# A change to a kernel

A Trainium2 kernel in Tile for eight cores. Each change is traced through the code before it is run; then its result is given, and at the end why.

## The inputs

From the reference program:

~~~python
kernel_name = 'mk_cond_seq_d2_seqx_r4_4821d2'
~~~

The reference program's inputs, by name, type and shape, before any split over the cores:

~~~text
x: bfloat16 [8, 512, 256]
cond_256: bfloat16 [8, 64]
L0_cond_norm_w: bfloat16 [256, 64]
L0_cond_up_w: bfloat16 [2048, 256]
L0_cond_down_w: bfloat16 [256, 1024]
L1_cond_attn_gamma_w: bfloat16 [256, 64]
L1_cond_attn_beta_w: bfloat16 [256, 64]
L1_cond_W_q: bfloat16 [256, 256]
L1_cond_W_k: bfloat16 [256, 256]
L1_cond_W_v: bfloat16 [256, 256]
L1_cond_W_o: bfloat16 [256, 256]
L1_cond_attn_alpha_w: bfloat16 [256, 64]
L1_cond_ffn_gamma_w: bfloat16 [256, 64]
L1_cond_ffn_beta_w: bfloat16 [256, 64]
L1_cond_gate_w: bfloat16 [1024, 256]
L1_cond_hidden_w: bfloat16 [1024, 256]
L1_cond_out_w: bfloat16 [256, 1024]
L1_cond_out_b: bfloat16 [256]
L1_cond_ffn_alpha_w: bfloat16 [256, 64]
~~~

## The kernel

This version passes the check below. Parts that the changes do not touch are left out, as marked.

~~~python
import concourse.tile as tile
from concourse import mybir
from concourse.masks import make_identity
from concourse.libnrt import PhysicalAddress, logical_to_physical_core_id
from concourse.replica_groups import get_dma_mask_from_physical
F32 = mybir.dt.float32
BF16 = mybir.dt.bfloat16
FP16 = mybir.dt.float16
ALU = mybir.AluOpType
ACT = mybir.ActivationFunctionType
AX = mybir.AxisListType
CORES = ("core_a", "core_b", "hbm")
P = 128
NT = 4
D = 256
EPS = 1e-6
SAFE = -1.0
STARTS = [
    4000, 4800, 4000, 4400, 5400, 5680, 4335, 4668, 5002, 5472, 5202, 8843, 8040, 10390, 10993, 11193, 11720, 13263, 12820, 14120, 13803, 14660, 15130,
    14073, 14930, 15460, 16360, 17780, 17980, 18080, 0, 550, 11160, 10600, 4000, 14120, 6800, 8600, 15920, 5942, 6982, 6880, 7837, 10053, 11063, 8022,
    7502, 9670, 9090, 10653, 11263, 12533, 6462, 8542, 7460, 10250, 17440, 18180, 18910, 13253, 21580, 17980, 23830, 24610, 25680, 26410, 7500, 8507,
    9983, 9062, 9870, 10830, 11863, 12663, 13603, 14013, 14460, 13920, 15200, 15470, 16230, 17030, 17430, 18380, 18980, 19720, 20320, 20600, 21320, 22420,
    23170, 23480, 24500, 25250, 25030, 25760, 26480, 27030, 26750, 27230, 24100, 24570, 11830, 10790, 12550, 11510, 13673, 14860, 16160, 16830, 17040,
    17720, 17830, 18100, 19380, 20380, 20780, 21180, 21820, 23080, 23680, 23960, 24840, 25560, 26240, 26590, 29345, 30130, 27480, 28210, 30547, 29143,
    28920, 30000, 27210, 27680, 12733, 11310, 19140, 18560, 19980, 20450, 21180, 21380, 21660, 21450, 22960, 23230, 23700, 25710, 26110, 26510, 27530,
    28200, 28740, 29480, 30560, 33480, 34095, 33835, 34560, 35290, 36555, 37285, 38215, 38015, 38085, 38645, 35190, 35890, 19860, 19340, 20700, 20120,
    21480, 25080, 26680, 26950, 27230, 26950, 28540, 28810, 29343, 30240, 30640, 32035, 32635, 33165, 33705, 33985, 34605, 38180, 38790, 38530, 39475,
    40205, 41565, 42295, 43225, 43025, 43655, 43095, 43090, 43560, 28540, 29943, 30817, 30747, 31227, 30887, 31057, 31567, 31737, 31397, 38695, 39050,
    43625, 43975, 32700, 33505, 39580, 45605, 51885, 46705, 44505, 21730, 22220, 22760, 23430, 23100, 22560, 23700, 24300, 24500, 24950, 26910, 27430,
    27930, 28130, 28400, 41005, 44415, 28010, 28690, 30140, 28275, 29170, 31935, 29080, 29650, 33115, 29875, 30610, 31305, 31670, 32465, 33995, 32435,
    32945, 33630, 38430, 38990, 40270, 38945, 39470, 41100, 31040, 31505, 34095, 31405, 31985, 34460, 32850, 33425, 35825, 33215, 33905, 35090, 33730,
    34395, 36455, 34195, 34875, 35725, 35460, 35925, 37450, 35925, 36405, 37350, 39210, 39950, 41000, 40005, 40470, 41465, 40470, 40950, 42890, 40735,
    41430, 42990, 41200, 41910, 44100, 42095, 42560, 44565, 42360, 43040, 44465, 42625, 43520, 44665, 36190, 36885, 38080, 37085, 37550, 38330, 37550,
    38030, 38845, 37815, 38510, 40370, 43360, 44000, 45030, 43775, 44480, 45425, 44200, 44960, 46055, 44765, 45440, 46155, 47135, 47840, 48540, 47560,
    48320, 49175, 48075, 48800, 49805, 48640, 49280, 50375, 49275, 49760, 50475, 49540, 50240, 51185, 49960, 50720, 52985, 50575, 51200, 54230, 50920,
    51680, 52620, 51560, 52160, 53350, 52090, 52640, 53450, 53085, 53600, 54595, 53550, 54080, 55225, 53815, 54560, 55590, 54330, 55040, 56750, 54960,
    55520, 56850, 45160, 45920, 47875, 45640, 46400, 48440, 46255, 46880, 47975, 46600, 47360, 48340, 55690, 56480, 57215, 56220, 57440, 58210, 56485,
    56960, 58110, 57315, 57920, 58725, 58310, 58880, 59625, 58825, 59360, 60040, 59090, 59840, 60785, 59725, 60320, 61150, 60140, 60800, 62775, 60520,
    61280, 62045, 61250, 61760, 62675, 61515, 62240, 62920, 41000, 44965, 45265, 45905, 46255, 46865, 47335, 47950, 48575, 48855, 49475, 50225, 50835,
    50575, 47875, 51295, 52355, 53120, 53800, 51825, 52720, 54980, 54695, 55325, 56000, 56680, 60885, 61780, 62245, 63065, 63595, 66425, 68105, 46455,
    46755, 47400, 47750, 48905, 49375, 49845, 50385, 50665, 52985, 54080, 54460, 54720, 51185, 57580, 57845, 58400, 59125, 55955, 56950, 59915, 62145,
    62410, 62875, 63870, 64730, 65265, 65805, 66625, 67685, 68825, 70065, 57340, 57640, 58575, 58925, 59355, 60535, 61005, 61545, 61825, 62445, 64275,
    64990, 64730, 69365, 67155, 67420, 68015, 69165, 68365, 68630, 69955, 65530, 65795, 66405, 67085, 66060, 66325, 67875, 71235, 71765, 73055, 73595,
    63220, 63520, 64125, 64530, 64995, 65465, 66005, 66605, 66885, 67605, 68215, 68565, 68565, 67405, 69645, 69910, 70375, 71055, 70705, 70970, 71435,
    72375, 70175, 70440, 70905, 71715, 69115, 69380, 69845, 72715, 73255, 73785, 74515, 75055, 70175,
]
class Buf:
    def __init__(self, kind, make):
        self.kind, self.make, self.ap = kind, make, None
        self.writers, self.users, self.free_order = [], [], False
    def __getitem__(self, k):
        return self.ap[k]
class Op:
    __slots__ = ("eng", "dur", "fn", "deps", "bufs", "prio", "start", "end", "left", "kind", "after")
class Plan:
    LOOK, CROSS, SAME = 0.3, 0.2, {"PE": 0.0, "DVE": 0.13, "ACT": 0.2, "POOL": 0.1, "X": 0.0}
    def __init__(self, slots, fill):
        self.ops, self.slots, self.fill = [], slots, fill
    def op(self, eng, dur, fn, r=(), w=(), prio=0, kind="", at=0.0):
        o = Op()
        o.eng, o.dur, o.fn, o.prio, o.kind, o.after = eng, dur, fn, prio, kind, at
        deps = []
        for b in r:
            deps += b.writers
        for b in w:
            if not b.free_order:
                deps += [x for x in b.writers if x.eng == "PE"]
        o.deps = list(dict.fromkeys(deps))
        for b in w:
            b.writers.append(o)
        o.bufs = list(dict.fromkeys(list(r) + list(w)))
        for b in o.bufs:
            b.users.append(o)
        self.ops.append(o)
        return o
    def hold(self, b):
        self.early = b
        self.taken = {b.kind: [b]}
    def place(self, starts):
        assert len(starts) == len(self.ops)
        for o, t in zip(self.ops, starts):
            o.start = t / 1000
            o.end = o.start + o.dur
    def emit(self):
        order = sorted(self.ops, key=lambda o: (o.start, ("PE", "ACT", "DVE", "POOL", "X").index(o.eng)))
        pe_t = min(o.start for o in order if o.eng == "PE")
        for o in order:
            if o.eng == "PE":
                gap = o.start - pe_t
                if self.fill and gap > 0.25:
                    self.fill(gap)
                pe_t = o.end
            for b in o.bufs:
                if b.ap is None:
                    b.ap = b.make()
            o.fn()
def input_shard_spec():
    return {"x": (CORES, None, None), "cond_256": (CORES, None)}
def kernel(tc, ins, outs):
    nc = tc.nc
    V, S, G, T = nc.vector, nc.scalar, nc.gpsimd, nc.tensor
    PSUM = tile.bass.MemoryType.PSUM
    from contextlib import ExitStack
    with ExitStack() as es:
        cp = es.enter_context(tc.tile_pool(name="const", bufs=1))
        wk = es.enter_context(tc.tile_pool(name="work", bufs=2))
        misc = es.enter_context(tc.tile_pool(name="misc", bufs=2, space=PSUM))
        accp = es.enter_context(tc.tile_pool(name="acc", bufs=1, space=PSUM))
        ups = ExitStack()
        upp = ups.enter_context(tc.tile_pool(name="upp", bufs=4, space=PSUM))
        bigp = []
        def big_tile(shape, name, tag="b", dt=F32):
            if not bigp:
                ups.close()
                bigp.append(es.enter_context(tc.tile_pool(name="big", bufs=1, space=PSUM)))
            return bigp[0].tile(shape, dt, name=name, tag=tag, bufs=3 if tag == "b" else 1)
        xin = ins["x"][0]
        xT = cp.tile([P, 2, 512], BF16, name="xT")
# ... lines 119 to 121 left out
        condb = cp.tile([P, 64], BF16, name="condb")
        S.dma_start(out=condb[:], in_=ins["cond_256"][0, :].partition_broadcast(P))
        cw = cp.tile([P, 14, 64], BF16, name="cw")
        S.dma_start(out=cw[:, 0:2, :], in_=ins[names[0]].rearrange("(t p) c -> p t c", p=P))
        x = cp.tile([P, NT, D], BF16, name="x")
        G.dma_start(out=x[:], in_=xin.rearrange("(t p) d -> p t d", p=P))
        dnN = cp.tile([P, 2, 1024], BF16, name="dnN")
        for i, n in list(enumerate(names))[1:3]:
            G.dma_start(out=cw[:, 2 * i:2 * i + 2, :], in_=ins[n].rearrange("(t p) c -> p t c", p=P))
        outb = cp.tile([P, 2], BF16, name="outb")
        upT = [cp.tile([P, 2, 512], BF16, name=f"upT{i}") for i in range(4)]
# ... lines 133 to 137 left out
        for n in ("W_q", "W_k", "W_v"):
            w = cp.tile([P, 2, D], BF16, name=n)
            nc.sync.dma_start_transpose(out=w[:], in_=ins["L1_cond_" + n][:, :])
            wqkv.append(w)
        woT = cp.tile([P, 2, D], BF16, name="woT")
        nc.sync.dma_start_transpose(out=woT[:], in_=ins["L1_cond_W_o"][:, :])
        gaT = cp.tile([P, 2, 1024], BF16, name="gaT")
        nc.sync.dma_start_transpose(out=gaT[:], in_=ins["L1_cond_gate_w"][:, :])
        hiT = cp.tile([P, 2, 1024], BF16, name="hiT")
        nc.sync.dma_start_transpose(out=hiT[:], in_=ins["L1_cond_hidden_w"][:, :])
        ouT = cp.tile([P, 8, D], BF16, name="ouT")
# ... lines 149 to 153 left out
        E = mybir.EngineType
        es2.enter_context(tc.manual_schedule(engines={E.PE, E.Activation, E.DVE, E.Pool}))
        es2 = es.enter_context(ExitStack())
        E = mybir.EngineType
        es2.enter_context(tc.manual_schedule(engines={E.PE, E.Activation, E.DVE, E.Pool}))
        def ct(shape, dt, name):
            t_ = cp.tile(shape, dt, name=name)
            return Buf(None, lambda: t_)
        def sb(shape, dt, name, bufs):
            slots[name] = bufs
            return lambda: Buf(name, lambda: wk.tile(shape, dt, name=name, bufs=bufs))
        slots = {"m": 2, "b": 3, "Oa": 1, "Ob": 1, "Oc": 1, "u": 4}
        def ps(pool, tag, shape, dt, name):
            return Buf(tag, lambda: pool.tile(shape, dt, name=name, tag=tag))
        wz = cp.tile([P, 512], BF16, name="wz")
        V.memset(wz[:], 0.0)
        wps = misc.tile([P, 512], F32, name="wps", tag="m")
        for i in range(58):
            T.matmul(wps[:, 0:P], wz[:, 0:P], wz[:, 0:P], start=True, stop=True)
        gel = cp.tile([P, 1], BF16, name="gel")
        S.activation(gel[:], wz[:, 0:1], ACT.Gelu)
        nhalf = cp.tile([P, NT], F32, name="nhalf")
        V.memset(nhalf[:], -0.5)
        onesb = cp.tile([P, P], BF16, name="onesb")
        V.memset(onesb[:], 1.0)
        onesf = cp.tile([P, P], F32, name="onesf")
        V.memset(onesf[:], 1.0)
        onesh = cp.tile([P, P], FP16, name="onesh")
        V.memset(onesh[:], 1.0)
        cneg = cp.tile([P, P], FP16, name="cneg")
        V.memset(cneg[:], -1536.0)
        wqp = []
        for i in range(2):
            wp = cp.tile([P, 2, 16, 32], BF16, name=f"wqp{i}")
            wqp.append(wp)
        idb = cp.tile([P, P], BF16, name="idb")
        make_identity(nc, idb[:])
        idh = cp.tile([P, P], FP16, name="idh")
        G.tensor_copy(idh[:], idb[:])
        vv = cp.tile([P, NT, 16, 17], BF16, name="vv")
        state = {"bank": None, "open": False, "wide": False}
        def fill(gap):
            if state["bank"] is None:
                return
            lo = 0 if state["wide"] else 400
            for _ in range(min(int(gap / (0.3 if lo == 0 else 0.1)), 24)):
                T.matmul(state["bank"][:, lo:512], wz[:, 0:P], wz[:, 0:512 - lo], start=not state["open"], stop=not state["open"], skip_group_check=True)
        pl = Plan(slots, fill)
        op = pl.op
        CV = {}
        cprod = cp.tile([P, 14, 64], F32, name="cprod")
        cv = cp.tile([P, 14], F32, name="cv")
        gmt = cp.tile([P, 4], F32, name="gm")
        def cond_vec(lo, hi, at, prio):
            b1, b2 = Buf(None, lambda: 0), Buf(None, lambda: 0)
            n = (hi - lo) * 64
            op("DVE", 0.07 + n / 960, lambda: V.tensor_tensor(cprod[:, lo:hi, :], cw[:, lo:hi, :], condb[:].unsqueeze(1).to_broadcast([P, hi - lo, 64]), ALU.mult), w=[b1], at=at, prio=prio)
            op("DVE", 0.07 + n / 960, lambda: V.tensor_reduce(cv[:, lo:hi], cprod[:, lo:hi, :], AX.X, ALU.add), r=[b1], w=[b2], prio=prio)
            return b2
        A_ALPHA = 22.0
        A_X, A_C, A_UP, A_DN, A_W, A_FF = 4.0, 4.2, (5.2, 6.3, 8.7, 9.6), 7.8, (10.6, 11.1, 11.5, 12.2), (14.8, 16.8, 18.9)
        rstd_m = sb([P, 1], F32, "rsm", 4)
        def rstd(ss, out, prio, n=1):
            ms = rstd_m() if n == 1 else ct([P, n], F32, "msx")
            op("POOL", 0.18, lambda: G.tensor_scalar(ms[:], ss[:], D * EPS, 0.0, ALU.add, ALU.add), r=[ss], w=[ms], prio=prio)
            op("POOL", 0.52 if n == 1 else 1.0, lambda: G.tensor_tensor(out[:], ms[:], nhalf[:, 0:n], ALU.pow), r=[ms], w=[out], prio=prio)
        ssx = ct([P, NT], F32, "ssx")
# ... lines 221 to 230 left out
        nsc, xsT = ct([P, 2], F32, "nsc"), ct([P, 2, NT * P], BF16, "xsT")
        op("DVE", 0.07, lambda: V.tensor_scalar(nsc[:], cv[:, 0:2], 1.0, 16.0, ALU.add, ALU.mult), r=[cb0], w=[nsc], prio=-1)
        for c in range(2):
            op("DVE", 0.27, lambda c=c: V.tensor_scalar(xsT[:, c, :], xT[:, c, :], nsc[:, c:c + 1], None, ALU.mult), r=[nsc], w=[xsT], prio=-1)
        wab, mw, sw = ct([P, 2], F32, "wab"), ct([P, 1], F32, "mw"), ct([P, 1], F32, "sw")
        wq0, wqT, wsum, wcol = ct([P, 8 * D], FP16, "wq0"), ct([P, 8, D], FP16, "wqT"), ct([P, 2, P], FP16, "wsum"), ct([P, 2], F32, "wcol")
        wq1 = cp.tile([P, 8 * D], FP16, name="wq1")
        aj = ct([P, 1024], BF16, "aj")
        op("DVE", 1.14, lambda: V.tensor_reduce(wab[:, 0:1], dnN[:, 0, :], AX.X, ALU.add, apply_absolute_value=True), w=[wab], at=A_DN, prio=0.2)
        op("ACT", 1.05, lambda: S.activation(aj[:], dnN[:, 1, :], ACT.Abs, accum_out=wab[:, 1:2]), w=[wab, aj], at=A_DN, prio=0.2)
        mwp = ps(misc, "m", [P, 1], F32, "mwp")
        def mw_mm():
            for i in range(2):
                T.matmul(mwp[:], onesf[:], wab[:, i:i + 1], start=(i == 0), stop=(i == 1))
# ... lines 245 to 248 left out
        for i in range(2):
            hs = slice(1024 * i, 1024 * i + 1024)
            op("POOL", 1.1, lambda i=i, hs=hs: G.tensor_scalar(wq0[:, hs], dnN[:, i, :], sw[:], 1536.0, ALU.mult, ALU.add), r=[sw], w=[wq0], prio=0.2)
            op("DVE", 0.34, lambda hs=hs: V.tensor_scalar(wq1[:, hs], wq0[:, hs], 1535.0, 1537.0, ALU.max, ALU.min), r=[wq0], w=[wcb[i]], prio=0.3)
        for g in range(2):
            wtp = ps(misc, "m", [P, 4, D], FP16, "wtp") if g else ps(accp, "Ob", [P, 4, D], FP16, "wtp")
            def wtr(i, g=g, wtp=wtp):
                for f in range(4):
                    T.transpose(wtp[:, f, i * P:(i + 1) * P], wq1[:, 1024 * i + (4 * g + f) * P:1024 * i + (4 * g + f + 1) * P], idh[:])
# ... lines 258 to 260 left out
            if g:
                op("DVE", 0.7, lambda wv=wv: V.tensor_scalar(*wv(), -1536.0, None, ALU.add), r=[wtp], w=[wqT], prio=0.45)
            else:
                op("ACT", 0.95, lambda wv=wv: S.activation(*wv(), ACT.Copy, bias=-1536.0), r=[wtp], w=[wqT], prio=0.3)
        wsp = ps(misc, "m", [P, 2], F32, "wsp")
        def wsum_mm():
            for i in range(2):
                for f in range(8):
                    T.matmul(wsp[:, i:i + 1], wqT[:, f, i * P:(i + 1) * P], onesh[:, 0:1], start=(f == 0), stop=(f == 7))
# ... lines 270 to 284 left out
        def alpha(prio):
# ... lines 286 to 289 left out
            for c in range(2):
                op("DVE", 0.17, lambda c=c: V.tensor_scalar(dg[:, c, :], idb[:], cv[:, 6 + c:7 + c], None, ALU.mult), r=[cb], w=[dg], prio=prio)
                op("DVE", 0.17, lambda c=c: V.tensor_scalar(dg[:, 2 + c, :], idb[:], cv[:, 12 + c:13 + c], 0.5, ALU.mult, ALU.mult), r=[cb], w=[dg], prio=prio)
                op("DVE", 0.17, lambda c=c: V.tensor_scalar(dg[:, 4 + c, :], idb[:], ab[:, c:c + 1], None, ALU.mult), r=[ab], w=[dg], prio=prio)
            for i in range(3):
                rp = ps(misc, "m", [P, D], F32, "rp")
                def mm(i=i, rp=rp):
                    for c in range(2):
                        T.matmul(rp[:, c * P:(c + 1) * P], onesb[:], dg[:, 2 * i + c, :], start=True, stop=True)
# ... lines 299 to 308 left out
        ges, hm = [], Buf(None, lambda: 0)
        def up(t, half, via_act):
            ug, uv = (ps(upp, "u", [P, 512], F32, n) for n in ("ug", "uv"))
            h = hb[t]
            def mm(u, g):
                for k in range(2):
                    T.matmul(u[:], xsT[:, k, t * P:(t + 1) * P], upT[2 * half + g][:, k, :], start=(k == 0), stop=(k == 1))
            for g, u in enumerate((ug, uv)):
                op("PE", 0.52, lambda g=g, u=u: mm(u, g), r=[xsT], w=[u], at=A_UP[2 * half + g], prio=2 + t)
            ge = gemk()
            gk = Buf(None, lambda: 0)
            ges.append(gk)
            op("ACT", 0.58, lambda: S.activation(ge[:], ug[:], ACT.Gelu, scale=rx[:, t:t + 1]), r=[ug, rx], w=[ge, gk], prio=0)
            hs = slice(half * 512, (half + 1) * 512)
            if via_act:
                va = vamk()
# ... lines 325 to 330 left out
        def absmax0(t):
            m0, a0 = am0mk(), am0mk()
            amax0[t] = a0
            op("DVE", 0.6, lambda: V.tensor_reduce(m0[:], hb[t][:, 0:512], AX.X, ALU.max, apply_absolute_value=True), r=[hb[t]], w=[m0], prio=2.5 + t if t else 0.6)
            op("DVE", 0.07, lambda: V.tensor_scalar(a0[:], m0[:], 1e-5, None, ALU.max), r=[m0], w=[a0], prio=2.5 + t if t else 0.6)
        sqmk, ssmk, rmk, hnmk, hTmk = sb([P, D], BF16, "sqn", 3), sb([P, 1], F32, "ssn", 4), sb([P, 1], F32, "rn", 4), sb([P, D], BF16, "hn", 3), sb([P, 2, P], BF16, "hT", 4)
        def norm_T(xt, xb_, gi, gbuf, bcol, act, prio, bank=None, spare=None):
# ... lines 338 to 345 left out
            else:
                op("POOL", 0.45, lambda: G.tensor_scalar(hn[:], xt(), r[:], 0.0, ALU.mult, ALU.add), r=[xb_, r], w=[hn], prio=prio)
            ob_ = [bank] if bank else []
            tp = Buf(None, lambda: bank.ap[:, 272:400].bitcast(BF16).rearrange("p (a b) -> p a b", a=2)) if bank else spare([P, 2, P], BF16, "tpn")
            def tr():
                for c in range(2):
                    T.transpose(tp[:, c, :], hn[:, c * P:(c + 1) * P], idb[:])
            op("PE", 0.15, tr, r=[hn] + ob_, w=[tp], prio=prio)
            def ev(c, a):
                if a:
                    S.activation(hT[:, c, :], tp[:, c, :], ACT.Identity, scale=gmt[:, gi + c:gi + c + 1], bias=cv[:, bcol + c:bcol + c + 1])
                else:
                    V.tensor_scalar(hT[:, c, :], tp[:, c, :], gmt[:, gi + c:gi + c + 1], cv[:, bcol + c:bcol + c + 1], ALU.mult, ALU.add)
            for c in range(2):
                a = act and (c == 1 or 1 < prio < 5)
                op("ACT" if a else "DVE", 0.35 if a else 0.26, lambda c=c, a=a: ev(c, a), r=[tp, gbuf] + ob_, w=[hT], prio=prio)
            return hT
        x1 = [ct([P, D], F32, f"x1_{t}") for t in range(NT)]
        qT = [ct([P, 4, 4, P], BF16, f"qT{t}") for t in range(NT)]
        vz = Buf(None, lambda: 0)
        op("POOL", 1.0, lambda: G.memset(vv[:], 1.0), w=[vz], prio=9, at=4.0)
        qz = [Buf(None, lambda: 0) for t in range(NT)]
        for t in range(NT):
            qT[t].ap = qT[t].make()
            op("POOL", 1.8, lambda t=t: G.memset(qT[t][:], 0.0), w=[qz[t]], prio=9 + t, at=6.8)
        qcmk = sb([P, 4, P], BF16, "qc", 2)
        kA = cp.tile([P, 4, NT, P], BF16, name="kA")
        kT = [Buf(None, lambda t=t: kA[:, :, t, :]) for t in range(NT)]
        vb = [Buf(None, lambda: 0) for t in range(NT)]
        def chain(t, gbuf):
            p = 2 + t if t else 0.5
            h, am, a127, sc, ysc, q, qt = hb[t], ammk(), a1mk(), scmk(), ysmk(), qmk(), qtmk()
            a0 = amax0[t]
            op("DVE", 0.6, lambda: V.tensor_reduce(am[:], h[:, 512:], AX.X, ALU.max, apply_absolute_value=True), r=[h], w=[am], prio=p)
            op("DVE", 0.07, lambda: V.tensor_scalar(a127[:], am[:], a0[:], 1.0 / 127.0, ALU.max, ALU.mult), r=[am, a0], w=[a127], prio=p)
            op("DVE", 0.08, lambda: V.reciprocal(sc[:], a127[:]), r=[a127], w=[sc], prio=p)
            if t <= 1:
                op("DVE", 0.4, lambda: V.tensor_scalar(q[:], h[:], sc[:], 1536.0, ALU.mult, ALU.add), r=[sc, h], w=[q], prio=p)
            else:
                op("POOL", 1.1, lambda: G.tensor_scalar(q[:], h[:], sc[:], 1536.0, ALU.mult, ALU.add), r=[sc, h], w=[q], prio=p)
            op("POOL", 0.2, lambda: G.tensor_scalar(ysc[:], a127[:], mw[:], 0.0, ALU.mult, ALU.add), r=[a127, mw], w=[ysc], prio=p)
            qTp = ps(misc, "m", [P, 8, P], FP16, "qTp")
            def tr(lo):
                for f in range(lo, lo + 4):
                    T.transpose(qTp[:, f, :], q[:, f * P:(f + 1) * P], idh[:])
# ... lines 391 to 393 left out
            def spare(shape, dt, name):
                return ps(accp, "Ob", shape, dt, name) if t < 2 else Buf("Oc", lambda: big_tile(shape, name, "Oc", dt))
            yp = spare([P, D], F32, "yp")
            def dn(lo):
                for f in range(lo, lo + 3):
                    if f == 8:
                        T.matmul(yp[:], cneg[:], wsum[:].rearrange("p a b -> p (a b)"), start=False, stop=True)
                    else:
                        T.matmul(yp[:], qt[:, f, :], wqT[:, f, :], start=(f == 0), stop=False)
            for lo in (0, 3, 6):
                op("PE", 0.4, lambda lo=lo: dn(lo), r=[qt, wqT] + ([wsum] if lo == 6 else []) + ([hm] if t >= 2 else []), w=[yp], prio=p)
            op("DVE", 0.4, lambda: V.scalar_tensor_tensor(x1[t][:], yp[:], ysc[:], x[:, t, :], ALU.mult, ALU.add), r=[yp, ysc], w=[x1[t]], prio=p)
            hT = norm_T(lambda: x1[t][:], x1[t], 0, gbuf, 4, t < 2, p, None, spare)
            qc = qcmk()
            for i, dst in ((1, kT[t]), (0, qc)):
                qp = ps(misc, "m", [P, 4, P], F32, "qp")
                def mm(i=i, qp=qp):
                    for cc in range(4):
                        for k in range(2):
                            T.matmul(qp[:, cc, :], wqp[i][:].rearrange("p k h e -> p k (h e)")[:, k, cc * P:(cc + 1) * P], hT[:, k, :], start=(k == 0), stop=(k == 1))
                op("PE", 0.53, mm, r=[hT, wqpb[i]], w=[qp], prio=p)
                if t < 2:
# ... lines 416 to 418 left out
            for j in range(4):
                E_ = G if j >= 2 and t else V
                op("POOL" if E_ is G else "DVE", 0.56 if E_ is G else 0.2, lambda j=j, E_=E_: E_.tensor_copy(qT[t][32 * j:32 * j + 32, :, j, :], qc[32 * j:32 * j + 32, :, :]), r=[qc, qz[t]], w=[qT[t]], prio=p)
            vp = spare([P, D], F32, "vp")
            def mmv():
                for k in range(2):
                    T.matmul(vp[:], hT[:, k, :], wqkv[2][:, k, :], start=(k == 0), stop=(k == 1))
# ... lines 426 to 431 left out
        Ob = [Buf("Oa", lambda: accp.tile([P, 512], F32, name="O", tag="Oa")), Buf("Ob", lambda: accp.tile([P, 512], F32, name="O", tag="Ob")),
              Buf("Oc", lambda: big_tile([P, 512], "O", "Oc")), Buf("Oa", lambda: accp.tile([P, 512], F32, name="O", tag="Oa"))]
# ... lines 434 to 438 left out
        units = []
        def scores(dst, qi, kt, cc):
            T.matmul(dst[:].rearrange("p j q -> p (j q)"), kT[kt][:, cc, :], qT[qi][:, cc].rearrange("p j q -> p (j q)"), start=True, stop=True)
        def exps(dst, src):
            S.activation(dst[:], src[:], ACT.Exp, scale=0.25)
        def values(qi, kt, cc, n, px):
            ob = Ob[qi].ap
            for j in range(4):
                hd = 4 * cc + j
                T.matmul(ob[:, 17 * hd:17 * hd + 17], px[:, j, :], vv[:, kt, hd, :], start=(n == 0 and j == 0), stop=(n == 15 and j == 3), skip_group_check=True)
        def unit(qi, kt, cc, prio):
            Sx = Buf("b", lambda: big_tile([P, 4, P], "Sx"))
            Px = pxmk()
            n = nblk[qi]
            nblk[qi] += 1
            un = [qi, kt, cc, 0, Sx, Px, n]
            units.append(un)
            def sc_():
                un[3] = 1
                state["S"] = Sx
                scores(Sx, qi, kt, cc)
            def ex_():
                un[3] = 2
                exps(Px, Sx)
            def av_():
                un[3] = 3
                state["bank"], state["open"] = Ob[qi].ap, True
                values(qi, kt, cc, n, Px)
                if n == 15:
                    state["bank"] = None
            b_ = Buf(None, lambda: 0)
            op("PE", 0.265, sc_, r=[kT[kt], qT[qi], hm] + chn[qi][-1:] + (guarded if qi >= 2 else []), w=[Sx, b_], prio=1)
            chn[qi].append(b_)
            op("ACT", 0.48, ex_, r=[Sx, exb], w=[Px], prio=prio)
            op("PE", 0.1, av_, r=[Px, vb[kt]] + ([first[qi]] if 0 < n < 15 else [Ob[qi]] if n else []), w=[Ob[qi]] + ([first[qi]] if n == 0 else []), prio=6)
        fl = cp.tile([1, 1], mybir.dt.int32, name="fl")
        regs = []
        def bound(gb):
            wsq, g2, bb = ct([P, 2, 2, D], BF16, "wsq"), ct([P, 2], BF16, "g2"), ct([P, 2], BF16, "bb")
            for i in range(2):
                op("DVE", 0.34, lambda i=i: V.tensor_tensor(wsq[:, :, i, :], wqkv[i][:], wqkv[i][:], ALU.mult), w=[wsq], prio=6.5, at=22.0)
            op("DVE", 0.07, lambda: V.tensor_tensor(g2[:], gmt[:, 0:2], gmt[:, 0:2], ALU.mult), r=[gb], w=[g2], prio=6.5, at=22.0)
            op("DVE", 0.07, lambda: V.tensor_copy(bb[:], cv[:, 4:6]), r=[gb], w=[bb], prio=6.5, at=22.0)
            n12, hs = ps(misc, "m", [P, 2, 4], F32, "n12"), ps(misc, "m", [1, 32], F32, "hs")
            def mm():
                for a in range(2):
                    for c in range(4):
                        cs = slice(c % 2 * P, c % 2 * P + P)
                        for k in range(2):
                            T.matmul(n12[:, a, c:c + 1], wqkv[c // 2][:, k, cs] if a else wsq[:, k, c // 2, cs], (bb if a else g2)[:, k:k + 1], start=(k == 0), stop=(k == 1))
            def mmh():
                for c in range(4):
                    T.matmul(hs[:, 8 * c:8 * c + 8], s2[:, c:c + 1], hind[:], start=True, stop=True)
            hind, nc_, s1, s2, s3, s4 = ct([P, 8], F32, "hind"), ct([P, 8], F32, "nc"), ct([P, 4], F32, "gs1"), ct([P, 4], F32, "gs2"), ct([1, 2], F32, "gs3"), ct([1, 1], F32, "gs4")
            flb = Buf(None, lambda: 0)
            op("DVE", 0.2, lambda: V.tensor_reduce(hind[:], idb[:].rearrange("p (h e) -> p h e", e=16), AX.X, ALU.add), w=[hind], prio=6.5, at=22.0)
            op("PE", 0.4, mm, r=[wsq, g2, bb], w=[n12], prio=6.5, at=22.0)
            op("DVE", 0.07, lambda: V.tensor_copy(nc_[:], n12[:].rearrange("p a c -> p (a c)")), r=[n12], w=[nc_], prio=6.5, at=22.0)
            op("DVE", 0.07, lambda: V.tensor_tensor(s1[:], nc_[:, 4:8], nc_[:, 4:8], ALU.mult), r=[nc_], w=[s1], prio=6.5, at=22.0)
            op("DVE", 0.07, lambda: V.tensor_tensor(s2[:], nc_[:, 0:4], s1[:], ALU.add), r=[nc_, s1], w=[s2], prio=6.5, at=22.0)
            op("PE", 0.3, mmh, r=[s2, hind], w=[hs], prio=6.5, at=22.0)
            op("DVE", 0.1, lambda: V.tensor_reduce(s3[:], hs[:].rearrange("p (i h) -> p i h", i=2), AX.X, ALU.max), r=[hs], w=[s3], prio=6.5, at=22.0)
            op("DVE", 0.07, lambda: V.tensor_tensor(s4[:], s3[:, 0:1], s3[:, 1:2], ALU.mult), r=[s3], w=[s4], prio=6.5, at=22.0)
            op("DVE", 0.07, lambda: V.tensor_scalar(fl[:], s4[:], 4.0 / 16.0, SAFE, ALU.mult, ALU.is_gt), r=[s4], w=[flb], prio=6.5, at=22.0)
            ldb = Buf(None, lambda: 0)
            def load():
                regs.append(nc.values_load(fl[0:1, 0:1], engines=[E.PE, E.Activation, E.DVE], min_val=0, max_val=1))
            op("X", 0.1, load, r=[flb], w=[ldb])
            return ldb
        mx, mneg, ind, px2 = cp.tile([P, 16], F32, name="mx"), cp.tile([P, 4, 32], BF16, name="mneg"), cp.tile([P, 4], F32, name="ind"), cp.tile([P, 4, P], BF16, name="px2")
        def guard(half):
            last = [un for un in units if un[3] and un[4] is state["S"]][0]
            scr = last[4].ap
            flat = scr[:].rearrange("p j q -> p (j q)")
            with tc.If(regs[0] > 0):
                if half == 0:
                    V.tensor_reduce(ind[:], idb[:].rearrange("p (j e) -> p e j", e=32)[:, 16:20, :], AX.X, ALU.add)
                    for cc in range(4):
                        V.tensor_scalar(kA[:, cc], kA[:, cc], ind[:, cc:cc + 1], None, ALU.add)
                    V.memset(mneg[:], 0.0)
                V.tensor_reduce(ind[:, 0:1], idb[:].rearrange("p (j e) -> p e j", e=32)[:, 24:25, :], AX.X, ALU.add)
                if half == 0:
                    for cc in range(4):
                        V.tensor_scalar(kA[:, cc], kA[:, cc], ind[:, 0:1], None, ALU.add)
                V.tensor_scalar(ind[:, 1:2], ind[:, 0:1], 400.0, None, ALU.mult)
                for qi in (2 * half, 2 * half + 1):
                    for j in range(4):
                        js = slice(32 * j, 32 * j + 32)
                        V.tensor_scalar(qT[qi][js, :, j, :], qT[qi][js, :, j, :], ind[js, 1:2], None, ALU.add)
                for qi in (2 * half, 2 * half + 1):
                    for hd in range(16):
                        T.matmul(flat, qT[qi][:, hd // 4, hd % 4, :], kA[:, hd // 4].rearrange("p t k -> p (t k)"), start=True, stop=True)
                        V.tensor_reduce(mx[:, hd:hd + 1], flat, AX.X, ALU.max)
                    V.tensor_scalar(mneg[:, :, 16:20], mx[:].rearrange("p (c j) -> p j c", c=4), -1.0, None, ALU.mult)
                    st = flat[:, 0:64].bitcast(BF16)
                    T.transpose(st, mneg[:].rearrange("p j e -> p (j e)"), idb[:])
                    for j in range(4):
                        js = slice(32 * j, 32 * j + 32)
                        V.tensor_tensor(qT[qi][js, :, j, :], qT[qi][js, :, j, :], st[js].unsqueeze(1).to_broadcast([32, 4, P]), ALU.add)
                for un in units:
                    qi, kt, cc, stage, Sx, Px, n = un
                    assert not (stage and qi >= 2)
                    if half == 0 and stage > 1:
                        p_ = px2 if stage == 3 else Px
                        scores(scr, qi, kt, cc)
                        exps(p_, scr)
                        if stage == 3:
                            values(qi, kt, cc, n, p_)
                for un in units:
                    if un[3] == 1 and (half == 0 or un is last):
                        scores(un[4], un[0], un[1], un[2])
        mine = cp.tile([P, NT, D], BF16, name="mine")
        mnb = [Buf(None, lambda: 0) for _ in range(NT)]
        rcmk, atmk, aTmk, x2mk, xbmk, acmk, thmk, t1mk = (sb([P, 16], F32, "rc", 2), sb([P, 256], BF16, "at", 2), sb([P, 2, P], BF16, "aT", 2), sb([P, D], F32, "x2", 2), sb([P, D], F32, "xb", 2),
                                                       sb([P, 2, 512], BF16, "ac", 2), sb([P, 512], F32, "th", 2), sb([P, 512], F32, "t1", 2))
        hcmk, t3mk = sb([P, 512], BF16, "hc", 2), sb([P, 512], BF16, "t3", 2)
        def tail(qi, gbuf, p):
            rc, at, aT, x2, xb, ac = rcmk(), atmk(), aTmk(), x2mk(), xbmk(), acmk()
            Ov = lambda: Ob[qi][:, 0:272].rearrange("p (h e) -> p h e", h=16)
            op("DVE", 0.17, lambda: V.reciprocal(rc[:], Ov()[:, :, 16]), r=[Ob[qi]], w=[rc], prio=p)
            op("DVE", 0.35, lambda: V.tensor_tensor(at[:].rearrange("p (h e) -> p h e", h=16), Ov()[:, :, 0:16], rc[:].unsqueeze(2).to_broadcast([P, 16, 16]), ALU.mult), r=[Ob[qi], rc], w=[at], prio=p)
            tp = Buf(None, lambda: Ob[qi].ap[:, 272:400].bitcast(BF16).rearrange("p (a b) -> p a b", a=2))
            ob_ = [Ob[qi]]
            def tr():
                for c in range(2):
                    T.transpose(tp[:, c, :], at[:, c * P:(c + 1) * P], idb[:])
            op("PE", 0.15, tr, r=[at] + ob_, w=[tp], prio=p)
            op("DVE", 0.2, lambda: V.tensor_copy(aT[:], tp[:]), r=[tp] + ob_, w=[aT], prio=p)
            xp = Buf(None, lambda: Ob[qi].ap[:, 0:256])
            def wo():
                for k in range(2):
                    T.matmul(xp[:], aT[:, k, :], woS[:, k, :], start=(k == 0), stop=(k == 1))
            op("PE", 0.27, wo, r=[aT, woS] + ob_, w=[xp], prio=p)
            op("DVE", 0.34, lambda: V.tensor_tensor(x2[:], xp[:], x1[qi][:], ALU.add), r=[xp, x1[qi]] + ob_, w=[x2], prio=p)
            hT = norm_T(lambda: x2[:], x2, 2, gbuf, 10, qi == 3, p, Ob[qi] if qi else None, lambda sh, dt, n: ps(misc, "m", sh, dt, n))
            ob2 = ob_ if qi else []
            op("POOL", 0.7, lambda: G.tensor_tensor(xb[:], x2[:], rows[2][:], ALU.add), r=[x2, rows[2]], w=[xb], prio=p + 0.1)
            for hf in range(2):
                ga, hi = ((Buf("b", lambda n=n: big_tile([P, 4, P], n)) if qi == 3 or qi == 2 and hf else ps(misc, "m", [P, 4, P], F32, n)) for n in ("ga", "hi"))
                th, t1 = thmk(), (t3mk if qi == 3 else t1mk)()
                def mm(dst, w, f):
                    for k in range(2):
                        T.matmul(dst[:, f, :], w[:, k, (hf * 4 + f) * P:(hf * 4 + f + 1) * P], hT[:, k, :], start=(k == 0), stop=(k == 1))
                def gv(b):
                    return b[:].rearrange("p a b -> p (a b)")
                for f in range(0, 4, 2):
                    op("PE", 0.265, lambda f=f, ga=ga, hf=hf, mm=mm: [mm(ga, gaT, f), mm(ga, gaT, f + 1)], r=[hT], w=[ga], prio=p, at=A_FF[0])
                op("ACT", 0.48, lambda th=th, ga=ga, gv=gv: S.activation(th[:], gv(ga), ACT.Tanh, scale=0.5), r=[ga], w=[th], prio=p)
                op("DVE", 0.66, lambda th=th, ga=ga, t1=t1, gv=gv: V.scalar_tensor_tensor(t1[:], th[:], 1.0, gv(ga), ALU.add, ALU.mult), r=[ga, th], w=[t1], prio=p)
                for f in range(0, 4, 2):
                    op("PE", 0.265, lambda f=f, hi=hi, hf=hf, mm=mm: [mm(hi, hiT, f), mm(hi, hiT, f + 1)], r=[hT], w=[hi], prio=p, at=A_FF[1])
                if qi == 3:
                    hc = hcmk()
                    op("ACT", 0.48, lambda hi=hi, hc=hc, gv=gv: S.copy(hc[:], gv(hi)), r=[hi], w=[hc], prio=p)
                    op("DVE", 0.34, lambda hc=hc, t1=t1, hf=hf: V.tensor_tensor(ac[:, hf, :], t1[:], hc[:], ALU.mult), r=[hc, t1], w=[ac], prio=p)
                else:
                    op("DVE", 0.62, lambda hi=hi, t1=t1, hf=hf, gv=gv: V.tensor_tensor(ac[:, hf, :], t1[:], gv(hi), ALU.mult), r=[hi, t1], w=[ac], prio=p)
            o_ = Buf(None, lambda: Ob[qi].ap[:, 0:256]) if qi else ps(misc, "m", [P, D], F32, "op")
            for fh in range(2):
                def om(fh=fh):
                    for f in range(4 * fh, 4 * fh + 4):
                        T.matmul(o_[:], ac[:, f // 4, (f % 4) * P:(f % 4 + 1) * P], ouS[:, f, :], start=(f == 0), stop=(f == 7))
                op("PE", 0.53, om, r=[ac, ouS] + ob2, w=[o_], prio=p)
            op("DVE", 0.34, lambda: V.tensor_tensor(mine[:, qi, :], o_[:], xb[:], ALU.add), r=[o_, xb] + ob2, w=[mnb[qi]], prio=p)
        for t in range(NT):
            up(t, 0, t >= 1)
# ... lines 605 to 616 left out
        gd1 = Buf(None, lambda: 0)
        op("X", 0.1, lambda: guard(0), r=kT + qT[:2] + [ldb], w=[gd1])
        op("X", 0.1, lambda: guard(1), r=qT[2:] + [gd1], w=[gd])
        guarded = [gd]
        pairs = [(0, 0), (0, 1), (1, 0), (1, 1), (0, 2), (0, 3), (1, 2), (1, 3)] + [(q, k) for q in (2, 3) for k in range(4)]
        for n, (qi, kt) in enumerate(pairs):
            for cc in range(4):
                unit(qi, kt, cc, 10 + n)
        every = cp.tile([P, 8, NT, D], BF16, name="every")
        link = []
        def open_link():
            link.append(es3.enter_context(tc.collective(replica_groups=[list(range(8))], shared_outs=[every[:]], sems=NT)))
        def send(qi):
            cc = link[0]
            for arm in tc.SwitchCoreId([E.Pool], n=128):
                rank = arm.logical % 8
                me = [logical_to_physical_core_id(arm.logical - rank + r, arm.node_id_4) for r in range(8)]
                dst = PhysicalAddress.from_phys(me[0])
                cc.remote_dma(every[:, rank, qi, :], mine[:, qi, :], remote_sem=cc.sems[qi], pid=dst.pnc, routing_id=dst.rid, dma_engine_mask=get_dma_mask_from_physical(me[rank], me[0]))
                if rank == 0:
                    cc.wait_inc(cc.sems[qi], sum(get_dma_mask_from_physical(me[r], me[0]).bit_count() for r in range(8)), acquire=[every[:, :, qi, :]])
        def store(arm, qi):
            for h, e in ((0, nc.sync), (1, S)) if arm.logical % 8 == 0 else ():
                e.dma_start(out=outs[0][4 * h:4 * h + 4].rearrange("r (t p) d -> p r t d", p=P)[:, :, qi, :], in_=every[:, 4 * h:4 * h + 4, qi, :])
        lk = Buf(None, lambda: 0)
        op("POOL", 0.5, open_link, w=[lk], prio=0, at=41.0)
        for qi in range(NT):
# ... lines 644 to 646 left out
        def last_bank():
            state["bank"], state["open"], state["wide"] = fb.ap, False, True
# ... lines 649 to 661 left out
~~~

## The check

Each version is built for the chip and then run in the instruction-level simulator with its race detector on. The run must end, and the outputs must be finite and agree with the reference within bounds. A version can fail by a data race, a semaphore race, a deadlock, NaN or inf, wrong values, a read of memory that it has not written, or a refusal by the build. The simulator fills memory that was never written with NaN and refuses most reads of bytes that still belong to an earlier tile. Tile gives a tile its slot at its first write; tiles of one tag take their slots in the order in which the code first writes them, while other ready work may be reordered; a deadlock over slots is found when the kernel is built.

## Change 1, to the kernel above

~~~diff
--- before.py
+++ after.py
@@ -16,33 +16,33 @@
 EPS = 1e-6
 SAFE = -1.0
 STARTS = [
-    4000, 4800, 4000, 4400, 5400, 5680, 4335, 4668, 5002, 5472, 5202, 8843, 8040, 10390, 10993, 11193, 11720, 13263, 12820, 14120, 13803, 14660, 15130,
-    14073, 14930, 15460, 16360, 17780, 17980, 18080, 0, 550, 11160, 10600, 4000, 14120, 6800, 8600, 15920, 5942, 6982, 6880, 7837, 10053, 11063, 8022,
-    7502, 9670, 9090, 10653, 11263, 12533, 6462, 8542, 7460, 10250, 17440, 18180, 18910, 13253, 21580, 17980, 23830, 24610, 25680, 26410, 7500, 8507,
-    9983, 9062, 9870, 10830, 11863, 12663, 13603, 14013, 14460, 13920, 15200, 15470, 16230, 17030, 17430, 18380, 18980, 19720, 20320, 20600, 21320, 22420,
-    23170, 23480, 24500, 25250, 25030, 25760, 26480, 27030, 26750, 27230, 24100, 24570, 11830, 10790, 12550, 11510, 13673, 14860, 16160, 16830, 17040,
-    17720, 17830, 18100, 19380, 20380, 20780, 21180, 21820, 23080, 23680, 23960, 24840, 25560, 26240, 26590, 29345, 30130, 27480, 28210, 30547, 29143,
-    28920, 30000, 27210, 27680, 12733, 11310, 19140, 18560, 19980, 20450, 21180, 21380, 21660, 21450, 22960, 23230, 23700, 25710, 26110, 26510, 27530,
-    28200, 28740, 29480, 30560, 33480, 34095, 33835, 34560, 35290, 36555, 37285, 38215, 38015, 38085, 38645, 35190, 35890, 19860, 19340, 20700, 20120,
-    21480, 25080, 26680, 26950, 27230, 26950, 28540, 28810, 29343, 30240, 30640, 32035, 32635, 33165, 33705, 33985, 34605, 38180, 38790, 38530, 39475,
-    40205, 41565, 42295, 43225, 43025, 43655, 43095, 43090, 43560, 28540, 29943, 30817, 30747, 31227, 30887, 31057, 31567, 31737, 31397, 38695, 39050,
-    43625, 43975, 32700, 33505, 39580, 45605, 51885, 46705, 44505, 21730, 22220, 22760, 23430, 23100, 22560, 23700, 24300, 24500, 24950, 26910, 27430,
-    27930, 28130, 28400, 41005, 44415, 28010, 28690, 30140, 28275, 29170, 31935, 29080, 29650, 33115, 29875, 30610, 31305, 31670, 32465, 33995, 32435,
-    32945, 33630, 38430, 38990, 40270, 38945, 39470, 41100, 31040, 31505, 34095, 31405, 31985, 34460, 32850, 33425, 35825, 33215, 33905, 35090, 33730,
-    34395, 36455, 34195, 34875, 35725, 35460, 35925, 37450, 35925, 36405, 37350, 39210, 39950, 41000, 40005, 40470, 41465, 40470, 40950, 42890, 40735,
-    41430, 42990, 41200, 41910, 44100, 42095, 42560, 44565, 42360, 43040, 44465, 42625, 43520, 44665, 36190, 36885, 38080, 37085, 37550, 38330, 37550,
-    38030, 38845, 37815, 38510, 40370, 43360, 44000, 45030, 43775, 44480, 45425, 44200, 44960, 46055, 44765, 45440, 46155, 47135, 47840, 48540, 47560,
-    48320, 49175, 48075, 48800, 49805, 48640, 49280, 50375, 49275, 49760, 50475, 49540, 50240, 51185, 49960, 50720, 52985, 50575, 51200, 54230, 50920,
-    51680, 52620, 51560, 52160, 53350, 52090, 52640, 53450, 53085, 53600, 54595, 53550, 54080, 55225, 53815, 54560, 55590, 54330, 55040, 56750, 54960,
-    55520, 56850, 45160, 45920, 47875, 45640, 46400, 48440, 46255, 46880, 47975, 46600, 47360, 48340, 55690, 56480, 57215, 56220, 57440, 58210, 56485,
-    56960, 58110, 57315, 57920, 58725, 58310, 58880, 59625, 58825, 59360, 60040, 59090, 59840, 60785, 59725, 60320, 61150, 60140, 60800, 62775, 60520,
-    61280, 62045, 61250, 61760, 62675, 61515, 62240, 62920, 41000, 44965, 45265, 45905, 46255, 46865, 47335, 47950, 48575, 48855, 49475, 50225, 50835,
-    50575, 47875, 51295, 52355, 53120, 53800, 51825, 52720, 54980, 54695, 55325, 56000, 56680, 60885, 61780, 62245, 63065, 63595, 66425, 68105, 46455,
-    46755, 47400, 47750, 48905, 49375, 49845, 50385, 50665, 52985, 54080, 54460, 54720, 51185, 57580, 57845, 58400, 59125, 55955, 56950, 59915, 62145,
-    62410, 62875, 63870, 64730, 65265, 65805, 66625, 67685, 68825, 70065, 57340, 57640, 58575, 58925, 59355, 60535, 61005, 61545, 61825, 62445, 64275,
-    64990, 64730, 69365, 67155, 67420, 68015, 69165, 68365, 68630, 69955, 65530, 65795, 66405, 67085, 66060, 66325, 67875, 71235, 71765, 73055, 73595,
-    63220, 63520, 64125, 64530, 64995, 65465, 66005, 66605, 66885, 67605, 68215, 68565, 68565, 67405, 69645, 69910, 70375, 71055, 70705, 70970, 71435,
-    72375, 70175, 70440, 70905, 71715, 69115, 69380, 69845, 72715, 73255, 73785, 74515, 75055, 70175,
+    4403, 4000, 4400, 4800, 5400, 5680, 4200, 4738, 5072, 5272, 5542, 8843, 8040, 10183, 10993, 11193, 11660, 13263, 12760, 14093, 13803, 14633, 15103,
+    14073, 14903, 15433, 16333, 16933, 17343, 17443, 0, 550, 11100, 14073, 4000, 16633, 14633, 6800, 8600, 6012, 7052, 6880, 7837, 10053, 11063, 7572,
+    6532, 9670, 7460, 10653, 11263, 12533, 8092, 8612, 9090, 10830, 17003, 17943, 19883, 19423, 21143, 20263, 22993, 23880, 25750, 26480, 7500, 8507,
+    9983, 9132, 10583, 10250, 11863, 12663, 13603, 14013, 14433, 13873, 15173, 15443, 16203, 17003, 17403, 17803, 18543, 19283, 19883, 20163, 20883,
+    21963, 22340, 22643, 24880, 25610, 23193, 23973, 25350, 25550, 24950, 25150, 23723, 24453, 12143, 11103, 12863, 11823, 13673, 14833, 16133, 16803,
+    17543, 16433, 18203, 18473, 18943, 19943, 20343, 20743, 21363, 23573, 24173, 24453, 25173, 25810, 26160, 26510, 27155, 28300, 27685, 28780, 29537,
+    31497, 29460, 30020, 28780, 29260, 13253, 11623, 18703, 18123, 19543, 20013, 20743, 20943, 21223, 21013, 22523, 22793, 23280, 24480, 25410, 25960,
+    26960, 27490, 28260, 28540, 30580, 33245, 33595, 33855, 35370, 36135, 34475, 35205, 35935, 36735, 36005, 37015, 36730, 37200, 12733, 18903, 17543,
+    19683, 21023, 24350, 26680, 26880, 27160, 26950, 29050, 29320, 29907, 30785, 31450, 31850, 32450, 32980, 33520, 33800, 36565, 37945, 38295, 38555,
+    39025, 39755, 41450, 42180, 43110, 42910, 42980, 43540, 40650, 41120, 27830, 28563, 29467, 30847, 30917, 30607, 31327, 29737, 29297, 31087, 33395,
+    34115, 37530, 37880, 44005, 44855, 34645, 44100, 41500, 39510, 38410, 21293, 22870, 22000, 23210, 22600, 22670, 24080, 26350, 26550, 26750, 29855,
+    30507, 30777, 31257, 31527, 40555, 44300, 26360, 26860, 28215, 26625, 27340, 28315, 26890, 27820, 28680, 28415, 29530, 30420, 29590, 30055, 34010,
+    30155, 30620, 33545, 30520, 31100, 32250, 31185, 31650, 32350, 32450, 32915, 33645, 32715, 33395, 34110, 32980, 34310, 35005, 33745, 35270, 36630,
+    34210, 34790, 35900, 35105, 35750, 36530, 36000, 36465, 38560, 36265, 36945, 38095, 37000, 37465, 38460, 37265, 37945, 38660, 37680, 38425, 40550,
+    38195, 38905, 39820, 40920, 41460, 42510, 41185, 41940, 42975, 41980, 42445, 43175, 42245, 42925, 43905, 38760, 39385, 40185, 39555, 40020, 42610,
+    39920, 40500, 43075, 40285, 40980, 43540, 42710, 43405, 44420, 43275, 43885, 44565, 43640, 44365, 45045, 44155, 44845, 45825, 44665, 45325, 46460,
+    47135, 47725, 48460, 47550, 48205, 49340, 47925, 48685, 49705, 48560, 49165, 49845, 48925, 49645, 51420, 49440, 50125, 51320, 49945, 50605, 53145,
+    50525, 51085, 51785, 51055, 51565, 52415, 51520, 52045, 52780, 52515, 53005, 53950, 52880, 53485, 54330, 53245, 53965, 54695, 53685, 54445, 55855,
+    54430, 54925, 56485, 45295, 45805, 46935, 45560, 46285, 47035, 46195, 46765, 47815, 46560, 47245, 48825, 55060, 55885, 56850, 55590, 56365, 58625,
+    56220, 56845, 58425, 56585, 57325, 58525, 57480, 58285, 59030, 57745, 58765, 59710, 58160, 59245, 59925, 59130, 59725, 60555, 59445, 60205, 61550,
+    60025, 60685, 61450, 60655, 61165, 62180, 60920, 61645, 62325, 41000, 44205, 44505, 45145, 45495, 45925, 46395, 47085, 47635, 47915, 48535, 49190,
+    49540, 49800, 46935, 50260, 51885, 52525, 53205, 50790, 52150, 54385, 54065, 54795, 55405, 56085, 60290, 61185, 61650, 62470, 63000, 65830, 67510,
+    46125, 46735, 47400, 47750, 48190, 48660, 49130, 49900, 50180, 50800, 53510, 54125, 53865, 49200, 56950, 57215, 57805, 58560, 55325, 55955, 59350,
+    61650, 61915, 62380, 63275, 64135, 64670, 65210, 66030, 67090, 68230, 68770, 56785, 57085, 58010, 58360, 58760, 59970, 60440, 60980, 61260, 61880,
+    63680, 64135, 64395, 66810, 66560, 66825, 67420, 68570, 67770, 68035, 69360, 64935, 65200, 65810, 66490, 65465, 65730, 67280, 70640, 71170, 72460,
+    73000, 62625, 62925, 63530, 63935, 64400, 64870, 65410, 66010, 66290, 67010, 67620, 67970, 67970, 69770, 69050, 69315, 69780, 70460, 70110, 70375,
+    70840, 71780, 69580, 69845, 70310, 71120, 68520, 68785, 69250, 72120, 72660, 73190, 73920, 74460, 69050,
 ]
 class Buf:
     def __init__(self, kind, make):
@@ -516,15 +516,6 @@
                     for cc in range(4):
                         V.tensor_scalar(kA[:, cc], kA[:, cc], ind[:, cc:cc + 1], None, ALU.add)
                     V.memset(mneg[:], 0.0)
-                V.tensor_reduce(ind[:, 0:1], idb[:].rearrange("p (j e) -> p e j", e=32)[:, 24:25, :], AX.X, ALU.add)
-                if half == 0:
-                    for cc in range(4):
-                        V.tensor_scalar(kA[:, cc], kA[:, cc], ind[:, 0:1], None, ALU.add)
-                V.tensor_scalar(ind[:, 1:2], ind[:, 0:1], 400.0, None, ALU.mult)
-                for qi in (2 * half, 2 * half + 1):
-                    for j in range(4):
-                        js = slice(32 * j, 32 * j + 32)
-                        V.tensor_scalar(qT[qi][js, :, j, :], qT[qi][js, :, j, :], ind[js, 1:2], None, ALU.add)
                 for qi in (2 * half, 2 * half + 1):
                     for hd in range(16):
                         T.matmul(flat, qT[qi][:, hd // 4, hd % 4, :], kA[:, hd // 4].rearrange("p t k -> p (t k)"), start=True, stop=True)
~~~

### Trace

1. Hunks in order. Hunk 1 replaces the `STARTS` table, so it can alter the emission order on every engine, the first-write order of tags "m", "b", "u", "Oa", "Ob" and "Oc", and which units have which stage when each guard is emitted. Hunk 2 removes from `guard` nine lines: the reduce into `ind[:, 0:1]` from column 24, four adds to `kA`, the 400 multiply into `ind[:, 1:2]`, and the adds to `qT[2*half]` and `qT[2*half+1]`.

2. Is the table still the right length? `assert len(starts) == len(self.ops)` refuses a mismatch. No `op(...)` call changes, so the counts must agree. Line one has 23 entries in both tables. From there to `0, 550` each has 7 further entries before the pair. Between `0, 550` and `7500, 8507` each has 34. The row starting 9983 pairs off through 22420 and 21963. The guards and units pair as 41005, 44415, 28010 with 40555, 44300, 26360, and the end as 72375 ... 75055, 70175 with 71780 ... 74460, 69050. These segments match; the middle was compared only at such anchors.

3. What did the removed lines compute? `idb` viewed as "p e j" at e=24 and summed over j gives 1 where p % 32 == 24. So row 24 of each 32-row block of `kA` gained 1 and the same row of `qT` gained 400. Every score gained 400. The guard then measures `mx` over all 512 keys and adds its negative, so the constant cancelled. It was a forced large score for exercising the guard.

4. Does the rest still work without it? The kept reduce over `16:20` sets `ind[p, cc]` to 1 where p % 32 == 16+cc, and `kA[:, cc]` gains it. `mneg[:, j, 16+c]` gets -mx for head 4c+j. The transpose puts that at row 32j+16+c, and the add puts it into `qT` block j for all four cc, where only row 16+cc meets a 1. For cc=0, j=0 that is row 16; for cc=3, j=3 it is row 115. During the max pass those `qT` rows are the padding of the projected weights, whose fill is left out. The correction uses none of the deleted rows, and the bf16 maximum is now small instead of near 400, so rounding of `mneg` improves.

5. Does anything read a deleted value? `ind[:, 1:2]` was read only as the deleted 400 scalar and, before that, as `ind[:, cc:cc + 1]` just after the kept reduce. `ind[:, 0:1]` was also rewritten in half 1, and no half 1 reader remains. `mneg` is cleared in half 0, and half 1 rewrites columns 16 to 19. No unwritten bytes are met.

6. Is the guard still entered? `SAFE = -1.0` with `ALU.is_gt` makes `fl` equal 1 for any non-negative bound. Counting 14 bound operations back from the guards, the new starts are mm 24080, nc 26350, s1 26550, s2 26750, mmh 29855, s3 30507, s4 30777, fl 31257, load 31527. Each follows its producer: mmh ends at 30155 before 30507, and fl ends at 31327 before 31527. Guard 0 is at 40555, after the load.

7. Which units does guard 0 see? The new triplets for pair (0,2) are 37000/37465/38460, 37265/37945/38660, 37680/38425/40550, 38195/38905/39820. For (1,2) they are 38760/39385/40185, 39555/40020/42610, 39920/40500/43075, 40285/40980/43540. At 40555 the last score is (1,2) cc 3 with stage 1; cc 1 and cc 2 have stage 2; cc 0 and (0,2) cc 2 have stage 3. Pair (0,3) starts at 40920, after the guard.

8. Is the replay right with that mix? `scr` is the `Sx` of the last unit, whose exponential has not been emitted, so its tile is live. Stage 2 units recompute `Px`, which their later `av_` reads. Stage 3 units use `px2` and `values`. The replay meets n=0 of each query tile first, with `start=(n == 0 and j == 0)`. By the Trainium skill's PSUM page, that matmul clears the bits over the whole bank, so later heads overwrite first and then add; the old sums vanish. The last loop then restores `scr` with `scores(un[4], ...)`. That closes the replay.

9. Guard 1 now begins with a matmul into `scr` rather than vector work. At 44300 the latest score is (1,3) cc 3 at 44155, with its exponential at 44845. Unit (1,3) cc 2 also has stage 1, scored at 43640 with its exponential at 44365. Could its scores be lost? Only `scr` is overwritten, and `un is last` restores it; cc 2 has its own `Sx`. Two `Sx` tiles still await their exponentials, and no new "b" slot is wanted inside the guard, which of the `Sx` tiles writes only `scr`.

10. Does the assert `not (stage and qi >= 2)` hold? The first score with qi=2 is at 44665, and the smallest qi=3 entry seen is later still. Both guards precede them in the table.

11. Are the guard's inputs emitted earlier? For chain 3 the tail of its entries appears to be 39025 and 39755 for keys, 41450 and 42180 for queries, copies at 43110, 42910, 42980 and 43540, values at 40650 and 41120. The key eviction precedes 40555. The last Pool copy ends at 44100, before 44300. Some of these lines are left out, so the labels are read from the pattern.

12. Accumulation order: for qi=0, n=0 is at 28215 and n=15 at 43905, with the others between. For qi=1, n=0 is at 33645 and n=15 at 45825, the others ending by 45045. Both are sound.

13. Bank tags: `Ob[1]` is first written at 33645. Chain 1's `vp` must come before the 32250 values of (0,1), so the Ob spares are finished. `Ob[2]` takes Oc at 46460, after chain 3's values, since (0,3) uses them at 42510.

14. Engine neighbours: with the vector adds gone, the matmuls into `flat` follow the kept `kA` adds or the `qT` copies. The removed adds carried waits on earlier score reads of `qT` and `kA`; the kept adds touch the same tiles, and Tile tracks those dependencies itself. `flat` alternates a TensorE write and a VectorE read of one bank, which Tile serializes, avoiding the bank collision the Trainium skill warns of.

15. Could the new order starve tag "m" with two slots? `n12` lives from 24080 to 26420 and `hs` from 29855 to about 30610. Chain projections share the tag, and their exact lines are partly left out, so full occupancy cannot be formed. No printed line shows a third live tile.

16. Weighing: no fault was found. The deleted shift cancels mathematically, and the replay covers every stage seen. The riskiest access is guard 1's opening matmul over a pending `Sx`, closed by `if un[3] == 1 and (half == 0 or un is last)`. The residual risk is a slot deadlock in the new table. The forecast is that the version passes.

Verdict before the run: it passes the check (chance of passing: 90 in 100).

### Result

The version passed the check.

## Why change 1 passed

A near version produced NaN or inf:

~~~text
concourse.bass_interp.WorkerFailure: Worker process crashed during simulation: 1 (exit code 1), 2 (exit code 1), 3 (exit code 1), 4 (exit code 1), 5 (exit code 1), 6 (exit code 1), 7 (exit code 1), 8 (exit code 1)
Worker 1 raised bass_rust.NonfiniteError: dt.float32@Sx_1016_set:[[512, 128], [1, 512]]_acted has 65536 nonfinite elements, 100%
(The other workers' errors are in this exception's `raised`, and on stderr.)
~~~

From that version to this one (the hunks that bear on the fault; one other is left out):

~~~diff
--- before.py
+++ after.py
@@ -517,18 +517,9 @@
                         V.tensor_scalar(kA[:, cc], kA[:, cc], ind[:, cc:cc + 1], None, ALU.add)
                     V.memset(mneg[:], 0.0)
-                V.tensor_reduce(ind[:, 0:1], idb[:].rearrange("p (j e) -> p e j", e=32)[:, 24:25, :], AX.X, ALU.add)
-                if half == 0:
-                    for cc in range(4):
-                        V.tensor_scalar(kA[:, cc], kA[:, cc], ind[:, 0:1], None, ALU.add)
-                V.tensor_scalar(ind[:, 1:2], ind[:, 0:1], 400.0, None, ALU.mult)
-                for qi in (2 * half, 2 * half + 1):
-                    for j in range(4):
-                        js = slice(32 * j, 32 * j + 32)
-                        V.tensor_scalar(qT[qi][js, :, j, :], qT[qi][js, :, j, :], ind[js, 1:2], None, ALU.add)
                 for qi in (2 * half, 2 * half + 1):
                     for hd in range(16):
                         T.matmul(flat, qT[qi][:, hd // 4, hd % 4, :], kA[:, hd // 4].rearrange("p t k -> p (t k)"), start=True, stop=True)
                         V.tensor_reduce(mx[:, hd:hd + 1], flat, AX.X, ALU.max)
-                    V.tensor_scalar(mneg[:, :, 16:20], mx[:].rearrange("p (c j) -> p j c", c=4), 0.0, None, ALU.mult)
+                    V.tensor_scalar(mneg[:, :, 16:20], mx[:].rearrange("p (c j) -> p j c", c=4), -1.0, None, ALU.mult)
                     st = flat[:, 0:64].bitcast(BF16)
                     T.transpose(st, mneg[:].rearrange("p j e -> p (j e)"), idb[:])
~~~

The version holds because the nine deleted lines were a constant that the guard already took out again. They put 1 on every row 24 of each 32-row block of `kA` and 400 on the same rows of `qT`, so each score of a guarded query tile rose by 400. The place that could break is the reference shift: `V.tensor_scalar(mneg[:, :, 16:20], ..., -1.0, None, ALU.mult)`, transposed and added to `qT` rows 32j+16+c, where the kept `ind[:, cc:cc + 1]` adds put a 1 into `kA`. That path uses no deleted value, and without the shift it subtracts only the plain row maximum.

The near version keeps the 400 and multiplies `mx` by `0.0`, so nothing is subtracted. `exps` then computes exp(0.25 × 400), about exp(100) or 2.7e43, above fp32's 3.4e38. The message fits: `Sx_1016..._acted` has 65536 nonfinite elements, 128 × 512, 100%, a uniform shift and not a few large scores. Which unit owns that tile is not printed. `SAFE = -1.0` with `ALU.is_gt` makes the guarded branch run, so the line is exercised. The rule, exponent overflow without the maximum subtracted, comes from the code and the message. Factor `0.0` without the 400 was not run.

On a chip. No chip run of this version is shown, and a pass in the simulator leaves that open.

The trace in hindsight. The forecast was right. Steps 3 and 4 decided it: the added 400 was part of the measured maximum, and the correction rows do not depend on it. The recounts agree: 34 entries between the anchors of step 2, 14 bound operations in step 6, the unit stages at 40555 and 44300, row 115. The trace did not work out the exponent, 0.25 × 400 = 100, that makes the `-1.0` indispensable while the shift stands. Steps 11 and 15 rested partly on left-out lines; step 4 relied on unseen padding fill. The pass settles the slot doubt of step 15 and the unchecked middle of the table in step 2 for this build.

To carry over. When a constant added to the scores is removed or kept beside a softmax guard, check that the measured maximum includes it, that the maximum is still subtracted, and what scale times the constant would be in the exponent if it were not.
